# A change to a kernel

A Trainium2 kernel in raw Bass. Each change is traced through the code before it is run; then its result is given, and at the end why.

## The inputs

From the reference program:

~~~python
kernel_name = 'mk_gnn_resnorm_d4_gnn_r64_b6b0af'
~~~

The reference program's inputs, by name, type and shape:

~~~text
x: float32 [100000, 64]
src: int32 [25000]
dst: int32 [25000]
edge_attr_64: float32 [25000, 64]
edge_weight1: float32 [25000, 1]
L0_gnn_W1: float32 [64, 128]
L0_gnn_b1: float32 [128]
L0_gnn_W2: float32 [128, 64]
L0_gnn_b2: float32 [64]
L1_gnn_W_full: float32 [192, 128]
L1_gnn_b_full: float32 [128]
L1_gnn_bn1_g: float32 [128]
L1_gnn_bn1_b: float32 [128]
L1_gnn_bn2_g: float32 [64]
L1_gnn_bn2_b: float32 [64]
L2_gnn_W: float32 [64, 64]
L2_gnn_b: float32 [64]
L2_gnn_gamma: float32 [64]
L2_gnn_beta: float32 [64]
L3_gnn_W1: float32 [64, 64]
L3_gnn_b1: float32 [64]
L3_gnn_W2: float32 [64, 64]
L3_gnn_b2: float32 [64]
~~~

## The kernel

This version passes the check below. Parts that the changes do not touch are left out, as marked.

~~~python
import numpy as np
import concourse.bass as bass
import concourse.mybir as mybir
from contextlib import ExitStack
F32 = mybir.dt.float32
I32 = mybir.dt.int32
ALU = mybir.AluOpType
ACT = mybir.ActivationFunctionType
NODES, EDGES, D, HID = 100000, 25000, 64, 128
COLS = 500
PACK = 2 * COLS
TILE = 125
TILES = PACK // TILE
NODE_CHUNKS = NODES // PACK
BLOCKS = EDGES // PACK
NODE2_EARLY = 32
CHUNK_BUFFERS = 11
NAT = 100
# ... lines 19 to 24 left out
    def wait(self, eng, sem, value):
        eng.wait_ge(sem, value)
        if not isinstance(value, int) and id(eng) in self.passed:
            eng.sem_inc(self.passed[id(eng)], 1)
# ... lines 29 to 32 left out
class Phase:
    def __init__(self, sems, chunks, steps, dmas, slots=4):
        self.chunks, self.sems, self.steps, self.dmas = chunks, sems, steps, dmas
        self.slots = slots
# ... lines 37 to 51 left out
    def in_slot(self, u):
        return (self.chunks + self.slots - 1 - u) // self.slots
    def at(self, i, u):
        return self.slots * i + u
    def s(self, name):
        return self.sems.sem[name]
    def wait(self, eng, step, n, part=None):
        q = self.steps[step]
        part = q if part is None else part
        self.sems.wait(eng, self.s(step), self.base[step] + n * q + part)
    def free(self, eng, step, i, u):
        if not (isinstance(i, int) and i == 0):
            self.wait(eng, step, self.at(i, u) - self.slots)
    def landed(self, eng, dma, i, u):
        slot = f"{dma}{u}"
        self.sems.wait(eng, self.s(slot), self.base[slot] + (i + 1) * (16 * self.dmas[dma]))
    def stored(self, eng, dma, i, u):
        if not (isinstance(i, int) and i == 0):
            slot = f"{dma}{u}"
            self.sems.wait(eng, self.s(slot), self.base[slot] + i * (16 * self.dmas[dma]))
    def all_done(self, eng):
        for sem, value in self.ends:
            if value:
                eng.wait_ge(sem, value)
def in_groups(eng, P, body):
    body(0, range(P.slots))
    if P.chunks // P.slots > 1:
        with eng.Fori(1, P.chunks // P.slots) as i:
# ... lines 80 to 85 stand in the diff
        return nc.dram_tensor(name, list(shape), F32).ap()
    XDR, XSR = dram("xdr", BLOCKS, TILE, 512), dram("xsr", BLOCKS, TILE, 512)
    SLOTS = dram("slots", NODES, 4)
    XE = dram("xe", 2 * BLOCKS, 128, COLS)
# ... lines 90 to 94 left out
    X2D, X2S, HD = (dram(n, BLOCKS, 128, COLS) for n in ("x2d", "x2s", "hd"))
# ... lines 96 to 102 left out
    with ctx:
# ... lines 104 to 107 left out
        bank = [ctx.enter_context(nc.psum_tensor(f"bank{k}", [128, 512], F32)) for k in range(8)]
        ident, J, C, HALF = (sb(n, [128, 128]) for n in ("ident", "J", "C", "HALF"))
        MATS = ["w1a", "w1b", "w2a", "w2b", "w2ca", "w2cb", "srcf", "dstf", "nbrf", "srcc", "dstc",
                "nbrc", "wl2", "w31", "w32"]
        mats = sb("mats", [128, len(MATS), 128])
        M = {n: mats[:, k, :] for k, n in enumerate(MATS)}
# ... lines 114 to 118 left out
        K = {n: cols[:, k:k + 1] for k, n in enumerate(CN)}
# ... lines 120 to 133 left out
        def buffers(names, rows=()):
# ... lines 135 to 145 left out
        rows_in_all = sb("rows_in", [TILE, 2, 4, TILES, D])
        rows_in = [rows_in_all[:, k] for k in (0, 1)]
# ... lines 148 to 150 left out
        carry = sb("carry", [128, 1])
# ... lines 152 to 155 left out
        part, rank = sb("part", [TILE, PER]), sb("rank", [TILE, PER])
# ... lines 157 to 165 left out
        stats = {n: sb(f"stats_{n}", [128, k, 6]) for n, k in
# ... lines 167 to 172 left out
        LN = {"y": 1, "sq": 1, "var": 1, "lnv": 1, "rstd": 1, "out": 1}
        P_node0 = Phase(sems, NODE_CHUNKS, {"hid": 1, "relu0": 1, "relu1": 1, **LN}, {"ld": 1, "st": 1})
        P_e0 = Phase(sems, BLOCKS, {"tr": 1, "evs": 1, "evd": 1, "msg": 1, "scan": 4, "vec": 3, "hid": 1,
                                    "relu0": 1, "relu1": 1, "g": 1, "out": 1, "row": 1, "evrow": 1},
                     {"ld": 4, "st": 4})
        P_node0e = Phase(sems, 2 * BLOCKS, {"hid": 1, "relu0": 1, "relu1": 1, "g": 1, "evs": 1, **LN},
                         {"ld": 1, "st": 2})
        P_e1 = Phase(sems, BLOCKS, {"tr": 1, "msg": 2, "scan": 4, "vec": 3, **LN, "row": 1, "evrow": 1},
                     {"ld": 6, "st": 2})
        P_e2 = Phase(sems, BLOCKS, {"tr": 1, "evs": 1, "msg": 2, "vec": 1, "scan": 4, "t": 1, "evf": 1,
                                    "evc": 1, "bnf": 1, "bnc": 1}, {"ld": 7, "st": 4})
        P_e3 = Phase(sems, BLOCKS, {"act": 3, "msg": 2, **SIG, "vec": 2, "scan": 4, "out": 1, "bnf": 1}, {"ld": 4, "st": 1})
        P_e4 = Phase(sems, BLOCKS, {"msg": 1, "vec": 2, "act": 3, **LN, "row": 1, "evrow": 1}, {"ld": 2, "st": 2})
        P_node1 = Phase(sems, NODE_CHUNKS, {"vec": 2, "act": 3, **LN, "h": 1, "bnf": 1}, {"ld": 1, "st": 1})
        P_node1e = Phase(sems, 2 * BLOCKS, {"vec": 2, "act": 3, **LN}, {"ld": 1, "st": 1})
        P_e5 = Phase(sems, BLOCKS, {"tr": 1, "msg": 2, "scan": 4, "vec": 1, "h": 1, "evs": 1, "mask": 2,
# ... lines 189 to 193 left out
        P_node2 = Phase(sems, NODE2_EARLY, NODE2, {"ld": 1, "st": 1})
        P_e7 = Phase(sems, BLOCKS, {"tr": 1, "msg": 2, "hid": 1, "evs": 1, "evd": 1, "relu0": 1, "vec": 4,
                                    "scan": 4, "relu1": 1, "g": 1, "h": 1, "act": 1, "out": 1, "row": 1,
                                    "evrow": 1}, {"ld": 5, "st": 3})
        P_node2b = Phase(sems, NODE_CHUNKS - NODE2_EARLY, NODE2, {"ld": 1, "st": 1})
        P_e8 = Phase(sems, BLOCKS, {"tr": 1, "msg": 3, "scan": 4, "vec": 2, **SIG, "add": 1,
                                    **LN, "row": 1, "evrow": 1}, {"ld": 6})
# ... lines 201 to 233 left out
        for P in (P_node0, P_node0e, P_e4, P_node1, P_node1e, P_e6, P_e6s, P_node2, P_node2b):
            P.B = nodes
        P_e0.B = buffers(("o1", "o2", "a", "e", "f g b", "c", "d", "o0"), ROW_SETS["e0"][1])
        P_e1.B = buffers(("in0 a", "in1", "in2", "e f b c", "d", "g", "o0"), ROW_SETS["e1"][1])
        P_e2.B = buffers(("in0", "in1 b", "a", "o3", "o0", "o1", "o2"), ROW_SETS["e2"][1])
        P_e3.B = buffers(("in0", "in1", "e g h", "f in3 in4", "g2 a", "b c d", "o1", "o0"), ROW_SETS["e3"][1])
        P_e5.B = buffers(("in0", "in1", "in2", "o0", "e b", "o1", "f", "g"), ROW_SETS["e3"][1])
        P_e7.B = buffers(("in0 a", "in1", "b g", "c f in4 in3 h o0", "d", "e", "o1"), ROW_SETS["e7"][1])
        P_e8.B = buffers(("in0 a g o1 e", "in1", "in2", "b h c in3 in4 f", "d", "g2", "o0"), ROW_SETS["e8"][1])
        block = ctx.enter_context(nc.Block())
        @block.sync
        def _(sp):
# ... lines 246 to 304 left out
                      .then_inc(s_meta, 16)
                sp.wait_ge(s_rank, SORT_END)
                sp.sem_inc(s_ea, 16)
            with sp.Else():
                sp.dma_start(EA_S[1:1 + EDGES, :], ea_in).then_inc(s_ea, 16)
            sp.wait_ge(s_setup, SETUP_ROWS)
            store_factors(((11, "w"), (4, "same"), (6, "more"), (10, "dinv")))
            def run(P, load, store, before=None):
                if before:
                    before()
                last = P.in_slot(0)
                def slots(i):
                    return range(min(P.slots, P.chunks - i * P.slots))
                def loads(i, us):
                    for u in us:
                        for dst, src in load(i, u):
                            sp.dma_start(dst, src).then_inc(P.s(f"ld{u}"), 16)
                def stores(i, us):
                    for u in us:
                        for dst, src in store(i, u):
                            sp.dma_start(dst, src).then_inc(P.s(f"st{u}"), 16)
                loads(0, slots(0))
                loads(1, slots(1))
                stores(0, slots(0))
                if last - 2 > 1:
                    with sp.Fori(1, last - 2) as i:
                        loads(i + 1, slots(0))
                        stores(i, slots(0))
                loads(last - 1, slots(last - 1))
                stores(last - 2, slots(0))
                stores(last - 1, slots(last - 1))
            def load(i, u):
                P_node0.free(sp, "y", i, u)
                yield P_node0.B["in0"][:, u, :], xt[P_node0.at(i, u), :, :]
            def store(i, u):
                P_node0.wait(sp, "out", P_node0.at(i, u))
                yield X1[P_node0.at(i, u), :, :], P_node0.B["o0"][:, u, :]
            run(P_node0, load, store)
# ... lines 343 to 347 left out
            def load(i, u):
                n = P_e0.at(i, u)
                P_e0.free(sp, "out", i, u)
                gathered(sp, "xs", i, u)
                yield rows_in[0][:, u, :, :].rearrange("p t f -> p (t f)"), XSR[n, :, :]
                yield rows_in[1][:, u, :, :].rearrange("p t f -> p (t f)"), XDR[n, :, :]
                yield from factors(P_e0, "e0", u, n)
            def store(i, u):
# ... lines 356 to 370 left out
            def load(i, u):
                P_node0e.free(sp, "y", i, u)
                yield P_node0e.B["in0"][:, u, :], XE[P_node0e.at(i, u), :, :]
            def store(i, u):
                P_node0e.wait(sp, "evs", P_node0e.at(i, u))
                yield GU[P_node0e.at(i, u), :, :], P_node0e.B["o1"][:, u, :]
                P_node0e.wait(sp, "out", P_node0e.at(i, u))
                yield X1[P_node0e.at(i, u) + NODE_CHUNKS, :, :], P_node0e.B["o0"][:, u, :]
            run(P_node0e, load, store)
            P_node0e.all_done(sp)
            def load(i, u):
# ... lines 382 to 389 left out
            def store(i, u):
                n = P_e1.at(i, u)
                P_e1.wait(sp, "out", n)
                yield X1D[n, :, :], P_e1.B["o0"][:, u, :]
                P_e1.wait(sp, "evrow", n)
                yield table(1, n), flat(u)
# ... lines 396 to 398 left out
            def load(i, u):
# ... lines 400 to 410 left out
            def store(i, u):
# ... lines 412 to 423 left out
            def load(i, u):
                n = P_e3.at(i, u)
                P_e3.free(sp, "out", i, u)
                yield P_e3.B["in0"][:, u, :], TF[n, :, :]
                yield P_e3.B["in1"][:, u, :], TC[n, :, :]
                yield from factors(P_e3, "e3", u, n)
            def store(i, u):
                P_e3.wait(sp, "out", P_e3.at(i, u))
                yield UPD[P_e3.at(i, u), :, :], P_e3.B["o0"][:, u, :]
            run(P_e3, load, store)
            P_e3.all_done(sp)
            def load(i, u):
                P_e4.free(sp, "out", i, u)
                yield P_e4.B["in0"][:, u, :], X1F[P_e4.at(i, u), :, :]
                yield P_e4.B["in1"][:, u, :], UPD[P_e4.at(i, u), :, :]
            def store(i, u):
                P_e4.wait(sp, "out", P_e4.at(i, u))
                yield X2D[P_e4.at(i, u), :, :], P_e4.B["o0"][:, u, :]
                P_e4.wait(sp, "evrow", P_e4.at(i, u))
                yield table(2, P_e4.at(i, u)), flat(u)
            run(P_e4, load, store)
            P_e4.all_done(sp)
            def load(i, u):
                P_node1.free(sp, "out", i, u)
                yield P_node1.B["in0"][:, u, :], X1[P_node1.at(i, u), :, :]
            def store(i, u):
                P_node1.wait(sp, "out", P_node1.at(i, u))
                yield X2[P_node1.at(i, u), :, :], P_node1.B["o0"][:, u, :]
            run(P_node1, load, store)
            P_node1.all_done(sp)
            def load(i, u):
                P_node1e.free(sp, "out", i, u)
                yield P_node1e.B["in0"][:, u, :], X1[P_node1e.at(i, u) + NODE_CHUNKS, :, :]
            def store(i, u):
                P_node1e.wait(sp, "out", P_node1e.at(i, u))
                yield X2[P_node1e.at(i, u) + NODE_CHUNKS, :, :], P_node1e.B["o0"][:, u, :]
            run(P_node1e, load, store)
            P_node1e.all_done(sp)
            def load(i, u):
# ... lines 463 to 470 left out
            def store(i, u):
                n = P_e5.at(i, u)
                P_e5.wait(sp, "msg", n)
                yield X2S[n, :, :], P_e5.B["o0"][:, u, :]
                P_e5.wait(sp, "evs", n)
                yield HD[n, :, :], P_e5.B["o1"][:, u, :]
            run(P_e5, load, store)
            P_e5.all_done(sp)
            def load(i, u):
                P_e6.free(sp, "out", i, u)
                yield P_e6.B["in0"][:, u, :], HD[P_e6.at(i, u), :, :]
                yield P_e6.B["in1"][:, u, :], X2D[P_e6.at(i, u), :, :]
            def store(i, u):
                P_e6.wait(sp, "out", P_e6.at(i, u))
                yield X3D[P_e6.at(i, u), :, :], P_e6.B["o0"][:, u, :]
                P_e6.wait(sp, "evrow", P_e6.at(i, u))
                yield table(3, P_e6.at(i, u)), flat(u)
            run(P_e6, load, store)
            P_e6.all_done(sp)
            def load(i, u):
                P_e6s.free(sp, "out", i, u)
                yield P_e6s.B["in0"][:, u, :], X2S[P_e6s.at(i, u), :, :]
            def store(i, u):
                P_e6s.wait(sp, "out", P_e6s.at(i, u))
                yield X3S[P_e6s.at(i, u), :, :], P_e6s.B["o0"][:, u, :]
            run(P_e6s, load, store)
            P_e6s.all_done(sp)
            def node2(P, first):
                def load(i, u):
                    P.free(sp, "vec", i, u)
                    yield P.B["in0"][:, u, :], X2[P.at(i, u) + first, :, :]
                def store(i, u):
                    P.wait(sp, "evrow", P.at(i, u))
                    yield out.rearrange("(k p t) f -> k p (t f)", p=TILE, t=TILES)[P.at(i, u) + first, :, :], flat(u)
# ... lines 505 to 507 left out
            def load(i, u):
                n = P_e7.at(i, u)
                P_e7.free(sp, "out", i, u)
                gathered(sp, "ov3", i, u)
                yield rows_in[0][:, u, :, :].rearrange("p t f -> p (t f)"), OV[3][n, :, :]
                yield P_e7.B["in0"][:, u, :], X3S[n, :, :]
                yield P_e7.B["in1"][:, u, :], X3D[n, :, :]
                yield from factors(P_e7, "e7", u, n)
            def store(i, u):
                n = P_e7.at(i, u)
                P_e7.wait(sp, "act", n)
                yield QS[n, :, :], P_e7.B["o1"][:, u, :]
                P_e7.wait(sp, "out", n)
                yield QD[n, :, :], P_e7.B["o0"][:, u, :]
                P_e7.wait(sp, "evrow", n)
                yield table(4, n), flat(u)
# ... lines 524 to 539 left out
        def _(po):
# ... lines 541 to 579 left out
            def gather_pass(name, index, source, rows, bound, target, backwards=False):
                base = copies[0]
                skips = name.startswith("ov")
                def body(i, us):
                    pairs = [(half, us[2 * half:2 * half + 2]) for half in (0, 1) if us[2 * half:2 * half + 2]]
                    dst = grow if target is None else gat
# ... lines 586 to 670 left out
        def at_bank(P, u, k):
            return bank[8 // P.slots * u + k][:, 0:COLS]
        @block.tensor
        def _(pe):
            mm = nc.tensor.matmul
            def to_features(dst, rows):
                rows = rows.rearrange("p t f -> p (t f)")
                for j in range(4):
                    last = nc.tensor.transpose(dst[:, TILE * j:TILE * j + TILE], rows[:, 128 * j:128 * j + 128],
                                               ident[0:TILE, 0:TILE])
                return last
            def to_rows(dst, value):
                for j in range(4):
                    last = nc.tensor.transpose(dst[0:TILE, 128 * j:128 * j + 128], value[:, TILE * j:TILE * j + TILE],
                                               ident[:, :])
                return last
            def acc(dst, *pairs):
                for k, (w, v) in enumerate(pairs):
                    last = mm(dst, w, v, start=(k == 0), stop=(k == len(pairs) - 1))
                return last
            def one(dst, w, v):
                return mm(dst, w, v, start=True, stop=True)
            def hidden(P, u, buf):
                for h, name in enumerate(("w1a", "w1b")):
                    rows = slice(64 * h, 64 * h + 64)
                    last = one(at_bank(P, u, h), M[name][rows, :], P.B[buf][rows, u, :])
                return last
            def back(P, u, k, wa, wb, a, b, more=False):
                for h, name, buf in ((0, wa, a), (1, wb, b)):
                    rows = slice(64 * h, 64 * h + 64)
                    last = mm(at_bank(P, u, k)[rows, :], M[name][:, rows], P.B[buf][:, u, :], start=not more, stop=True)
# ... lines 702 to 711 left out
            for q, k in enumerate((1, 3, 5, 10)):
                for par in (0, 1):
                    last = one(bank[q][0:TILE, 128 * par:128 * par + NAT], nat[:, k, TILE * par:TILE * par + TILE],
# ... lines 715 to 740 left out
            def variance(P, i, u, k, sq="sq", var="var", lnv="lnv", buf="c"):
                P.free(pe, lnv, i, u)
                P.wait(pe, sq, P.at(i, u))
                one(at_bank(P, u, k), J[:, :], P.B[buf][:, u, :]).then_inc(P.s(var), 1)
            def rows_of(P, i, u, k, buf="o0", done="out"):
                P.free(pe, "evrow", i, u)
                P.wait(pe, done, P.at(i, u))
                to_rows(bank[8 // P.slots * u + k], P.B[buf][:, u, :]).then_inc(P.s("row"), 1)
            node0(P_node0, False)
            pe.wait_ge(s_info, PAIRS_OF_BLOCKS)
            for q, k in enumerate((1, 2)):
                for par in (0, 1):
                    last = one(bank[q][0:NAT, 128 * par:128 * par + TILE], src_info[:, par::2, k],
                               ident[0:TILE, 0:TILE])
            last.then_inc(s_pe_small, 1)
            pe.wait_ge(s_info, INFO_ROWS)
            def body(i, us):
                for u in us:
                    P_e0.landed(pe, "ld", i, u)
                    P_e0.free(pe, "evrow", i, u)
                    P_e0.free(pe, "out", i, u)
                    to_features(at_bank(P_e0, u, 0), rows_in[0][:, u])
                    to_features(at_bank(P_e0, u, 1), rows_in[1][:, u]).then_inc(P_e0.s("tr"), 1)
# ... lines 764 to 768 left out
                    P_e0.wait(pe, "relu1", P_e0.at(i, u))
                    back(P_e0, u, 0, "w2a", "w2b", "c", "d").then_inc(P_e0.s("g"), 1)
                for u in us:
                    rows_of(P_e0, i, u, 1)
# ... lines 773 to 810 stand in the diff
                one(bank[0][:, 0:2 * (k1 - k0)], HALF[:, :], mom[:, k0:k1, :].rearrange("p k c -> p (k c)"))\
                    .then_inc(s_pe_small, 1)
            halves_mean(STATS1, 0, 2)
            P_e3.all_done(pe)
            halves_mean(STATS2, 0, 1)
            pe.wait_ge(s_dv_small, STATS2B)
            one(bank[1][:, 0:1], C[:, :], K["t2"]).then_inc(s_pe_small, 1)
            def plain_ln(P, last=None, first=None):
                def body(i, us):
# ... lines 820 to 822 left out
                    for u in us:
                        P.free(pe, {"rows": "evrow", "h": "bnf", None: "out"}[last], i, u)
                        P.wait(pe, "vec", P.at(i, u))
                        one(at_bank(P, u, 0), C[:, :], P.B["c"][:, u, :]).then_inc(P.s("y"), 1)
                    for u in us:
                        variance(P, i, u, 1, buf="d")
                    for u in us:
                        if last == "rows":
                            rows_of(P, i, u, 0)
                        if last == "h":
                            P.wait(pe, "out", P.at(i, u))
                            one(at_bank(P, u, 0), M["wl2"], P.B["o0"][:, u, :]).then_inc(P.s("h"), 1)
                in_groups(pe, P, body)
                P.all_done(pe)
# ... lines 837 to 853 stand in the diff
            def first_h(P):
                def first(i, u):
                    P.landed(pe, "ld", i, u)
                    P.free(pe, "out", i, u)
                    one(at_bank(P, u, 0), M["wl2"], P.B["in0"][:, u, :]).then_inc(P.s("h"), 1)
                return first
            plain_ln(P_e6s, first=first_h(P_e6s))
            def node2(P):
                def body(i, us):
                    for u in us:
                        P.landed(pe, "ld", i, u)
                        P.free(pe, "evrow", i, u)
                        one(at_bank(P, u, 0), M["wl2"], P.B["in0"][:, u, :]).then_inc(P.s("h"), 1)
                    for u in us:
                        P.wait(pe, "vec", P.at(i, u))
                        one(at_bank(P, u, 1), C[:, :], P.B["b"][:, u, :]).then_inc(P.s("y"), 1)
# ... lines 870 to 930 left out
        def _(ac):
            act = nc.scalar.activation
            def square(P, i, u, k, bias, buf="c", y="y", sq="sq", var="var"):
                P.free(ac, var, i, u)
                P.wait(ac, y, P.at(i, u))
                act(P.B[buf][:, u, :], at_bank(P, u, k), ACT.Square, bias=bias).then_inc(P.s(sq), 1)
            def rstd(P, i, u, k, buf="g", var="var", lnv="lnv", name="rstd", read="out"):
                P.free(ac, read, i, u)
                P.wait(ac, var, P.at(i, u))
                act(P.B[buf][:, u, :], at_bank(P, u, k), ACT.Ln, bias=K["eps"]).then_inc(P.s(lnv), 1)
                P.wait(ac, lnv, P.at(i, u))
                act(P.B[buf][:, u, :], P.B[buf][:, u, :], ACT.Exp, scale=-0.5).then_inc(P.s(name), 1)
# ... lines 943 to 949 left out
            def rows_evac(P, i, u, k, stored=True):
                if stored:
                    P.stored(ac, "st", i, u)
                P.wait(ac, "row", P.at(i, u))
                act(rows_out[:, u, :, :].rearrange("p (h j) f -> p j h f", h=2),
                    bank[8 // P.slots * u + k][0:TILE, :].rearrange("p (j h f) -> p j h f", j=4, h=2), ACT.Copy)\
                    .then_inc(P.s("evrow"), 1)
# ... lines 957 to 988 left out
            act(nat[:, 10, :], nat[:, 7, :], ACT.Ln, bias=1.0).then_inc(s_setup, 1)
# ... lines 990 to 993 left out
            def body(i, us):
                for u in us:
                    P_e0.stored(ac, "st", i, u)
                    P_e0.wait(ac, "tr", P_e0.at(i, u))
                    act(P_e0.B["o1"][:, u, :], at_bank(P_e0, u, 0), ACT.Copy).then_inc(P_e0.s("evs"), 1)
                for u in us:
                    P_e0.free(ac, "g", i, u)
                    P_e0.wait(ac, "hid", P_e0.at(i, u))
                    act(P_e0.B["c"][:, u, :], at_bank(P_e0, u, 0), ACT.Relu, bias=K["b1"]).then_inc(P_e0.s("relu0"), 1)
                for u in us:
                    rows_evac(P_e0, i, u, 1)
# ... lines 1005 to 1030 stand in the diff
            ac.wait_ge(s_dv_small, STATS1B)
            def body(i, us):
                for u in us:
                    n = P_e3.at(i, u)
                    P_e3.landed(ac, "ld", i, u)
                    P_e3.free(ac, "vec", i, u)
                    act(P_e3.B["b"][:, u, :], P_e3.B["in1"][:, u, :], ACT.Abs, scale=K["s1c"], bias=K["t1c"]).then_inc(P_e3.s("act"), 1)
# ... lines 1038 to 1040 left out
                    act(P_e3.B["d"][:, u, :], P_e3.B["c"][:, u, :], ACT.Ln, bias=1.0).then_inc(P_e3.s("act"), 1)
# ... lines 1042 to 1048 left out
            def soft(P, source, ready, rows=None):
                def body(i, us):
                    for u in us:
# ... lines 1052 to 1054 left out
                        act(P.B["a"][:, u, :], P.B[source][:, u, :], ACT.Abs, bias=K["t2"]).then_inc(P.s("act"), 1)
# ... lines 1056 to 1058 left out
                        act(P.B["a"][:, u, :], P.B["a"][:, u, :], ACT.Ln, bias=1.0).then_inc(P.s("act"), 1)
                    for u in us:
                        square(P, i, u, 0, K["ct2"], "d")
                    for u in us:
                        rstd(P, i, u, 1)
                    if rows:
                        for u in us:
                            rows_evac(P, i, u, 0)
                in_groups(ac, P, body)
                P.all_done(ac)
# ... lines 1069 to 1080 stand in the diff
            def relu_bn(P, source, ready, rows=None):
                def body(i, us):
                    for u in us:
                        ready(i, u)
                        P.free(ac, "vec", i, u)
                        act(P.B["a"][:, u, :], source(u), ACT.Relu, scale=K["s3"], bias=K["t3"]).then_inc(P.s("act"), 1)
                    for u in us:
                        square(P, i, u, 0, 0.0, "d")
                    for u in us:
                        rstd(P, i, u, 1)
                    if rows:
                        for u in us:
                            rows_evac(P, i, u, 0)
# ... lines 1094 to 1154 left out
        def _(dv):
# ... lines 1156 to 1175 left out
            def sort_edges():
                done = [0]
# ... lines 1178 to 1286 left out
            const(v.tensor_copy(K["cb2"], bank[1][:, 0:1]))
            assert count[0] == CONST_END
            def own(P, step, n, ins, part=None):
                ins.then_inc(P.s(step), 1)
                P.wait(dv, step, n, part)
            def normed(P, i, u, ky, bias, out="o0", stored=True, rs="g"):
# ... lines 1293 to 1295 left out
                if bias is None:
                    ins = v.tensor_tensor(P.B[out][:, u, :], at_bank(P, u, ky), P.B[rs][:, u, :], ALU.mult)
                else:
                    ins = v.scalar_tensor_tensor(out=P.B[out][:, u, :], in0=at_bank(P, u, ky), scalar=bias,
# ... lines 1300 to 1334 left out
            def scan(P, n, u, out, same, msg):
                def part(k, ins):
                    own(P, "scan", n, ins, k)
                for h in (0, 1):
                    lo, hi = slice(64 * h, 64 * h + 64), slice(64 - 64 * h, 128 - 64 * h)
                    part(2 * h + 1, v.tensor_tensor_scan(out=out[lo, u, :], data0=same[lo, u, :], data1=msg[lo, u, :],
                                                         initial=carry[lo, 0:1], op0=ALU.mult, op1=ALU.add))
                    part(2 * h + 2, v.tensor_copy(carry[hi, 0:1], out[lo, u, COLS - 1:COLS]))
            def tt(out, a, b, op):
                return v.tensor_tensor(out, a, b, op)
            def body(i, us):
                for u in us:
# ... lines 1347 to 1357 left out
                    tt(P_e0.B["b"][:, u, :], P_e0.B["g"][:, u, :], P_e0.B["dinv"][:, u, :], ALU.mult).then_inc(P_e0.s("vec"), 1)
# ... lines 1359 to 1362 left out
                for u in us:
                    P_e0.wait(dv, "g", P_e0.at(i, u))
                    tt(P_e0.B["o0"][:, u, :], at_bank(P_e0, u, 0), P_e0.B["dinv"][:, u, :], ALU.mult).then_inc(P_e0.s("out"), 1)
            in_groups(dv, P_e0, body)
            P_e0.all_done(dv)
            def clear_carry(k):
                v.memset(carry[:, :], 0.0).then_inc(s_dconst, 1)
                dv.wait_ge(s_dconst, CONST_END + k)
            node0(P_node0e, True)
            clear_carry(1)
            def overlay(P, i, u, out):
                n = P.at(i, u)
                P.landed(dv, "ld", i, u)
# ... lines 1376 to 1417 stand in the diff
                ins.then_inc(s_dv_small, 1)
                small[0] += 1
                dv.wait_ge(s_dv_small, small[0])
            def moments(names):
                for k, name in enumerate(names):
                    sm(v.bn_aggr(mv[:, k, :], stats[name][:, :, :]))
# ... lines 1424 to 1427 left out
            def affine(mean, square, gain, shift, s, t):
                sm(v.tensor_tensor(K["tmp0"], mean, mean, ALU.mult))
                sm(v.tensor_tensor(K["tmp1"], square, K["tmp0"], ALU.subtract))
# ... lines 1431 to 1448 left out
                    own(P, "msg", n, v.tensor_scalar(P_e3.B["e"][:, u, :], P_e3.B["in1"][:, u, :], K["s1c"], K["t1c"],
                                                     ALU.mult, ALU.add), 1)
                    own(P, "msg", n, v.tensor_scalar(P_e3.B["f"][:, u, :], P_e3.B["in0"][:, u, :], K["s1f"], K["t1f"],
                                                     ALU.mult, ALU.add), 2)
# ... lines 1453 to 1459 left out
                    own(P, "vec", n, v.scalar_tensor_tensor(out=P_e3.B["g"][:, u, :], in0=P_e3.B["e"][:, u, :], scalar=0.0,
                                                            in1=P_e3.B["d"][:, u, :], op0=ALU.max, op1=ALU.add), 1)
# ... lines 1462 to 1489 left out
                    own(P, "vec", n, v.scalar_tensor_tensor(out=P.B["h"][:, u, :], in0=P.B["e"][:, u, :], scalar=K["nt2"],
                                                            in1=P.B["a"][:, u, :], op0=ALU.max, op1=ALU.add), 1)
# ... lines 1492 to 1497 left out
            def soft(P, stat):
                def body(i, us):
                    for u in us:
# ... lines 1501 to 1503 left out
                        own(P, "vec", n, v.scalar_tensor_tensor(out=P.B["h"][:, u, :], in0=P.B["in0"][:, u, :],
                                                                scalar=K["nt2"], in1=P.B["a"][:, u, :],
                                                                op0=ALU.max, op1=ALU.add), 1)
                        P.free(dv, "y", i, u)
                        tt(P.B["c"][:, u, :], P.B["h"][:, u, :], P.B["in0"][:, u, :], ALU.add).then_inc(P.s("vec"), 1)
                    for u in us:
                        if stat:
                            P.free(dv, "h", i, u)
                        normed(P, i, u, 0, K["ct2"])
                    if stat:
                        for u in us:
                            n = P.at(i, u)
                            P.wait(dv, "h", n)
                            v.bn_stats(stats["n"][:, bass.ds(n, 1), :], at_bank(P, u, 0)).then_inc(P.s("bnf"), 1)
                in_groups(dv, P, body)
                P.all_done(dv)
# ... lines 1520 to 1542 stand in the diff
            dv.wait_ge(s_pe_small, 8)
            sm(v.tensor_copy(hold[:, 0:6], bank[0][:, 0:6]))
            sm(v.tensor_tensor(hold[:, 2:4], hold[:, 2:4], hold[:, 4:6], ALU.subtract))
            sm(v.scalar_tensor_tensor(out=hold[:, 6:8], in0=hold[:, 2:4], scalar=float(EDGES) / NODES,
                                      in1=hold[:, 0:2], op0=ALU.mult, op1=ALU.add))
# ... lines 1548 to 1553 left out
            def relu_bn(P, x2):
                def body(i, us):
                    for u in us:
                        P.landed(dv, "ld", i, u)
                        P.free(dv, "y", i, u)
                        P.wait(dv, "act", P.at(i, u))
                        tt(P.B["c"][:, u, :], P.B["a"][:, u, :], P.B[x2][:, u, :], ALU.add).then_inc(P.s("vec"), 1)
                    for u in us:
                        normed(P, i, u, 0, None)
# ... lines 1563 to 1615 left out
                    v.scalar_tensor_tensor(out=P.B["o0"][:, u, :], in0=at_bank(P, u, 0), scalar=K["b32"], in1=P.B["dinv"][:, u, :],
                                           op0=ALU.add, op1=ALU.mult).then_inc(P.s("out"), 1)
# ... lines 1618 to 1642 left out
KEYS, PER = 5000, EDGES // TILE
# ... lines 1644 to 1691 left out
~~~

## The check

Each version is built for the chip and then run in the instruction-level simulator with its race detector on. The run must end, and the outputs must be finite and agree with the reference within bounds. A version can fail by a data race, a semaphore race, a deadlock, NaN or inf, wrong values, a read of memory that it has not written, or a refusal by the build. The simulator fills memory that was never written with NaN and refuses most reads of bytes that still belong to an earlier tile.

## Change 1, to the kernel above

~~~diff
--- before.py
+++ after.py
@@ -80,6 +80,24 @@
             body(i, range(P.slots))
     if P.chunks % P.slots:
         body(P.chunks // P.slots, range(P.chunks % P.slots))
+def in_turn(eng, P, stages):
+    groups, rest = P.chunks // 4, P.chunks % 4
+    def turns(i, before, slots):
+        for u in slots:
+            for lag, stage in stages:
+                if u - lag >= 0:
+                    stage(i, u - lag)
+                elif before is not None:
+                    stage(before, u - lag + 4)
+    turns(0, None, range(4))
+    turns(1, 0, range(4))
+    with eng.Fori(2, groups) as i:
+        turns(i, i - 1, range(4))
+    turns(groups, groups - 1, range(rest))
+    for u in range(rest, rest + max(lag for lag, _ in stages)):
+        for lag, stage in stages:
+            if u - lag < rest and lag:
+                stage(*((groups, u - lag) if u - lag >= 0 else (groups - 1, u - lag + 4)))
 def gnn(nc, xt, x, src_in, dstp, ea_in, ew, w1, w2, w2t, b1, b2, wf, bf, g1, be1, g2, be2,
         wl2, bl2, g3, be3, w31t, b31, w32t, b32, out):
     def dram(name, *shape):
@@ -773,38 +791,36 @@
             in_groups(pe, P_e0, body)
             P_e0.all_done(pe)
             node0(P_node0e, True)
-            def body(i, us):
-                for u in us:
-                    P_e1.landed(pe, "ld", i, u)
-                    P_e1.free(pe, "lnv", i, u)
-                    to_features(at_bank(P_e1, u, 0), rows_in[0][:, u]).then_inc(P_e1.s("tr"), 1)
-                for u in us:
-                    P_e1.free(pe, "evrow", i, u)
-                    P_e1.wait(pe, "vec", P_e1.at(i, u))
-                    one(at_bank(P_e1, u, 1), C[:, :], P_e1.B["c"][:, u, :]).then_inc(P_e1.s("y"), 1)
-                for u in us:
-                    variance(P_e1, i, u, 0, buf="d")
-                for u in us:
-                    rows_of(P_e1, i, u, 1)
-            in_groups(pe, P_e1, body)
+            def tr(i, u):
+                P_e1.landed(pe, "ld", i, u)
+                P_e1.free(pe, "lnv", i, u)
+                to_features(at_bank(P_e1, u, 0), rows_in[0][:, u]).then_inc(P_e1.s("tr"), 1)
+            def y(i, u):
+                P_e1.free(pe, "evrow", i, u)
+                P_e1.wait(pe, "vec", P_e1.at(i, u))
+                one(at_bank(P_e1, u, 1), C[:, :], P_e1.B["c"][:, u, :]).then_inc(P_e1.s("y"), 1)
+            def var(i, u):
+                variance(P_e1, i, u, 0, buf="d")
+            def rows(i, u):
+                rows_of(P_e1, i, u, 1)
+            in_turn(pe, P_e1, [(0, tr), (1, y), (1, var), (2, rows)])
             P_e1.all_done(pe)
-            def body(i, us):
-                for u in us:
-                    P_e2.landed(pe, "ld", i, u)
-                    P_e2.free(pe, "evf", i, u)
-                    P_e2.free(pe, "evc", i, u)
-                    to_features(at_bank(P_e2, u, 0), rows_in[0][:, u])
-                    to_features(at_bank(P_e2, u, 1), rows_in[1][:, u]).then_inc(P_e2.s("tr"), 1)
-                for u in us:
-                    n = P_e2.at(i, u)
-                    P_e2.wait(pe, "evs", n)
-                    P_e2.wait(pe, "msg", n)
-                    P_e2.wait(pe, "scan", n)
-                    for k, part in ((0, "f"), (1, "c")):
-                        last = acc(at_bank(P_e2, u, k), (M["src" + part], P_e2.B["o3"][:, u, :]), (M["dst" + part], P_e2.B["o0"][:, u, :]),
-                                   (M["nbr" + part], P_e2.B["a"][:, u, :]))
-                    last.then_inc(P_e2.s("t"), 1)
-            in_groups(pe, P_e2, body)
+            def tr(i, u):
+                P_e2.landed(pe, "ld", i, u)
+                P_e2.free(pe, "evf", i, u)
+                P_e2.free(pe, "evc", i, u)
+                to_features(at_bank(P_e2, u, 0), rows_in[0][:, u])
+                to_features(at_bank(P_e2, u, 1), rows_in[1][:, u]).then_inc(P_e2.s("tr"), 1)
+            def t(i, u):
+                n = P_e2.at(i, u)
+                P_e2.wait(pe, "evs", n)
+                P_e2.wait(pe, "msg", n)
+                P_e2.wait(pe, "scan", n)
+                for k, part in ((0, "f"), (1, "c")):
+                    last = acc(at_bank(P_e2, u, k), (M["src" + part], P_e2.B["o3"][:, u, :]), (M["dst" + part], P_e2.B["o0"][:, u, :]),
+                               (M["nbr" + part], P_e2.B["a"][:, u, :]))
+                last.then_inc(P_e2.s("t"), 1)
+            in_turn(pe, P_e2, [(0, tr), (1, t)])
             P_e2.all_done(pe)
             def halves_mean(want, k0, k1):
                 pe.wait_ge(s_dv_small, want)
@@ -837,17 +853,16 @@
             plain_ln(P_e4, "rows")
             plain_ln(P_node1, "h")
             plain_ln(P_node1e)
-            def body(i, us):
-                for u in us:
-                    P_e5.landed(pe, "ld", i, u)
-                    P_e5.free(pe, "evs", i, u)
-                    to_features(at_bank(P_e5, u, 0), rows_in[0][:, u]).then_inc(P_e5.s("tr"), 1)
-                for u in us:
-                    P_e5.free(pe, "mask", i, u)
-                    P_e5.wait(pe, "vec", P_e5.at(i, u))
-                    one(at_bank(P_e5, u, 0), M["wl2"], P_e5.B["b"][:, u, :])
-                    one(at_bank(P_e5, u, 1), M["wl2"], P_e5.B["in2"][:, u, :]).then_inc(P_e5.s("h"), 1)
-            in_groups(pe, P_e5, body)
+            def tr(i, u):
+                P_e5.landed(pe, "ld", i, u)
+                P_e5.free(pe, "evs", i, u)
+                to_features(at_bank(P_e5, u, 0), rows_in[0][:, u]).then_inc(P_e5.s("tr"), 1)
+            def h(i, u):
+                P_e5.free(pe, "mask", i, u)
+                P_e5.wait(pe, "vec", P_e5.at(i, u))
+                one(at_bank(P_e5, u, 0), M["wl2"], P_e5.B["b"][:, u, :])
+                one(at_bank(P_e5, u, 1), M["wl2"], P_e5.B["in2"][:, u, :]).then_inc(P_e5.s("h"), 1)
+            in_turn(pe, P_e5, [(0, tr), (1, h)])
             P_e5.all_done(pe)
             halves_mean(STATS3, 0, 3)
             plain_ln(P_e6, "rows")
@@ -1005,26 +1020,24 @@
             in_groups(ac, P_e0, body)
             P_e0.all_done(ac)
             node0(P_node0e, True)
-            def body(i, us):
-                for u in us:
-                    square(P_e1, i, u, 1, K["cb2"], "d")
-                for u in us:
-                    rstd(P_e1, i, u, 0)
-                for u in us:
-                    rows_evac(P_e1, i, u, 1)
-            in_groups(ac, P_e1, body)
+            def sq(i, u):
+                square(P_e1, i, u, 1, K["cb2"], "d")
+            def root(i, u):
+                rstd(P_e1, i, u, 0)
+            def evrow(i, u):
+                rows_evac(P_e1, i, u, 1)
+            in_turn(ac, P_e1, [(1, sq), (1, root), (2, evrow)])
             P_e1.all_done(ac)
-            def body(i, us):
-                for u in us:
-                    P_e2.free(ac, "t", i, u)
-                    P_e2.wait(ac, "tr", P_e2.at(i, u))
-                    act(P_e2.B["a"][:, u, :], at_bank(P_e2, u, 1), ACT.Copy).then_inc(P_e2.s("evs"), 1)
-                for u in us:
-                    P_e2.stored(ac, "st", i, u)
-                    P_e2.wait(ac, "t", P_e2.at(i, u))
-                    act(P_e2.B["o1"][:, u, :], at_bank(P_e2, u, 0), ACT.Identity, bias=K["bf"]).then_inc(P_e2.s("evf"), 1)
-                    act(P_e2.B["o2"][:, u, :], at_bank(P_e2, u, 1), ACT.Identity, bias=K["bc"]).then_inc(P_e2.s("evc"), 1)
-            in_groups(ac, P_e2, body)
+            def ea_rows(i, u):
+                P_e2.free(ac, "t", i, u)
+                P_e2.wait(ac, "tr", P_e2.at(i, u))
+                act(P_e2.B["a"][:, u, :], at_bank(P_e2, u, 1), ACT.Copy).then_inc(P_e2.s("evs"), 1)
+            def ev(i, u):
+                P_e2.stored(ac, "st", i, u)
+                P_e2.wait(ac, "t", P_e2.at(i, u))
+                act(P_e2.B["o1"][:, u, :], at_bank(P_e2, u, 0), ACT.Identity, bias=K["bf"]).then_inc(P_e2.s("evf"), 1)
+                act(P_e2.B["o2"][:, u, :], at_bank(P_e2, u, 1), ACT.Identity, bias=K["bc"]).then_inc(P_e2.s("evc"), 1)
+            in_turn(ac, P_e2, [(0, ea_rows), (1, ev)])
             P_e2.all_done(ac)
             small_rstd(STATS1 + 3, K["tmp1"])
             small_rstd(STATS1 + 8, K["tmp1"])
@@ -1069,12 +1082,11 @@
             soft(P_e4, "e", lambda i, u: P_e4.wait(ac, "msg", P_e4.at(i, u)), True)
             soft(P_node1, "in0", lambda i, u: P_node1.landed(ac, "ld", i, u))
             soft(P_node1e, "in0", lambda i, u: P_node1e.landed(ac, "ld", i, u))
-            def body(i, us):
-                for u in us:
-                    P_e5.stored(ac, "st", i, u)
-                    P_e5.wait(ac, "h", P_e5.at(i, u))
-                    act(P_e5.B["o1"][:, u, :], at_bank(P_e5, u, 0), ACT.Copy).then_inc(P_e5.s("evs"), 1)
-            in_groups(ac, P_e5, body)
+            def ev(i, u):
+                P_e5.stored(ac, "st", i, u)
+                P_e5.wait(ac, "h", P_e5.at(i, u))
+                act(P_e5.B["o1"][:, u, :], at_bank(P_e5, u, 0), ACT.Copy).then_inc(P_e5.s("evs"), 1)
+            in_turn(ac, P_e5, [(1, ev)])
             P_e5.all_done(ac)
             small_rstd(STATS3 + 5, K["tmp1"])
             ac.wait_ge(s_dv_small, STATS3B)
@@ -1376,42 +1388,39 @@
                 own(P, "msg", n, tt(P.B["in0"][:, u, :], P.B["in0"][:, u, :], P.B["keep"][:, u, :], ALU.mult), 1)
                 P.wait(dv, "tr", n)
                 own(P, "msg", n, tt(out[:, u, :], P.B["in0"][:, u, :], at_bank(P, u, 0), ALU.add), 2)
-            def body(i, us):
-                for u in us:
-                    n = P_e1.at(i, u)
-                    overlay(P_e1, i, u, P_e1.B["a"])
-                    P_e1.free(dv, "y", i, u)
-                    scan(P_e1, n, u, P_e1.B["e"], P_e1.B["same"], P_e1.B["a"])
-                    own(P_e1, "vec", n, tt(P_e1.B["f"][:, u, :], P_e1.B["e"][:, u, :], P_e1.B["in2"][:, u, :], ALU.add), 1)
-                    own(P_e1, "vec", n, tt(P_e1.B["b"][:, u, :], P_e1.B["f"][:, u, :], P_e1.B["dinv"][:, u, :], ALU.mult), 2)
-                    tt(P_e1.B["c"][:, u, :], P_e1.B["b"][:, u, :], P_e1.B["in1"][:, u, :], ALU.add).then_inc(P_e1.s("vec"), 1)
-                for u in us:
-                    normed(P_e1, i, u, 1, K["cb2"])
-            in_groups(dv, P_e1, body)
+            def sums(i, u):
+                n = P_e1.at(i, u)
+                overlay(P_e1, i, u, P_e1.B["a"])
+                P_e1.free(dv, "y", i, u)
+                scan(P_e1, n, u, P_e1.B["e"], P_e1.B["same"], P_e1.B["a"])
+                own(P_e1, "vec", n, tt(P_e1.B["f"][:, u, :], P_e1.B["e"][:, u, :], P_e1.B["in2"][:, u, :], ALU.add), 1)
+                own(P_e1, "vec", n, tt(P_e1.B["b"][:, u, :], P_e1.B["f"][:, u, :], P_e1.B["dinv"][:, u, :], ALU.mult), 2)
+                tt(P_e1.B["c"][:, u, :], P_e1.B["b"][:, u, :], P_e1.B["in1"][:, u, :], ALU.add).then_inc(P_e1.s("vec"), 1)
+            def out_rows(i, u):
+                normed(P_e1, i, u, 1, K["cb2"])
+            in_turn(dv, P_e1, [(0, sums), (1, out_rows)])
             P_e1.all_done(dv)
             clear_carry(2)
-            def body(i, us):
-                P = P_e2
-                for u in us:
-                    n = P_e2.at(i, u)
-                    P.stored(dv, "st", i, u)
-                    P.free(dv, "t", i, u)
-                    overlay(P, i, u, P_e2.B["o3"])
-                    own(P, "vec", n, v.scalar_tensor_tensor(out=P_e2.B["b"][:, u, :], in0=P_e2.B["more"][:, u, :], scalar=0.0,
-                                                            in1=P_e2.B["in1"][:, u, :], op0=ALU.is_equal, op1=ALU.mult))
-                    for q, h in enumerate((1, 0)):
-                        lo, hi = slice(64 * h, 64 * h + 64), slice(64 - 64 * h, 128 - 64 * h)
-                        own(P, "scan", n, v.tensor_tensor_scan(
-                            out=P_e2.B["o0"][lo, u, ::-1], data0=P_e2.B["more"][lo, u, ::-1], data1=P_e2.B["b"][lo, u, ::-1],
-                            initial=carry[lo, 0:1], op0=ALU.mult, op1=ALU.add), 2 * q + 1)
-                        own(P, "scan", n, v.tensor_copy(carry[hi, 0:1], P_e2.B["o0"][lo, u, 0:1]), 2 * q + 2)
-                for u in us:
-                    n = P_e2.at(i, u)
-                    P.wait(dv, "evf", n)
-                    v.bn_stats(stats["f"][:, bass.ds(n, 1), :], P_e2.B["o1"][:, u, :]).then_inc(P.s("bnf"), 1)
-                    P.wait(dv, "evc", n)
-                    v.bn_stats(stats["c"][:, bass.ds(n, 1), :], P_e2.B["o2"][:, u, :]).then_inc(P.s("bnc"), 1)
-            in_groups(dv, P_e2, body)
+            def sums(i, u, P=P_e2):
+                n = P_e2.at(i, u)
+                P.stored(dv, "st", i, u)
+                P.free(dv, "t", i, u)
+                overlay(P, i, u, P_e2.B["o3"])
+                own(P, "vec", n, v.scalar_tensor_tensor(out=P_e2.B["b"][:, u, :], in0=P_e2.B["more"][:, u, :], scalar=0.0,
+                                                        in1=P_e2.B["in1"][:, u, :], op0=ALU.is_equal, op1=ALU.mult))
+                for q, h in enumerate((1, 0)):
+                    lo, hi = slice(64 * h, 64 * h + 64), slice(64 - 64 * h, 128 - 64 * h)
+                    own(P, "scan", n, v.tensor_tensor_scan(
+                        out=P_e2.B["o0"][lo, u, ::-1], data0=P_e2.B["more"][lo, u, ::-1], data1=P_e2.B["b"][lo, u, ::-1],
+                        initial=carry[lo, 0:1], op0=ALU.mult, op1=ALU.add), 2 * q + 1)
+                    own(P, "scan", n, v.tensor_copy(carry[hi, 0:1], P_e2.B["o0"][lo, u, 0:1]), 2 * q + 2)
+            def bn(i, u, P=P_e2):
+                n = P_e2.at(i, u)
+                P.wait(dv, "evf", n)
+                v.bn_stats(stats["f"][:, bass.ds(n, 1), :], P_e2.B["o1"][:, u, :]).then_inc(P.s("bnf"), 1)
+                P.wait(dv, "evc", n)
+                v.bn_stats(stats["c"][:, bass.ds(n, 1), :], P_e2.B["o2"][:, u, :]).then_inc(P.s("bnc"), 1)
+            in_turn(dv, P_e2, [(0, sums), (2, bn)])
             P_e2.all_done(dv)
             small = [0]
             def sm(ins):
@@ -1520,23 +1529,21 @@
             soft(P_node1, True)
             soft(P_node1e, False)
             clear_carry(4)
-            def body(i, us):
-                P = P_e5
-                for u in us:
-                    n = P_e5.at(i, u)
-                    P.stored(dv, "st", i, u)
-                    overlay(P, i, u, P_e5.B["o0"])
-                    P.free(dv, "h", i, u)
-                    scan(P, n, u, P_e5.B["e"], P_e5.B["same"], P_e5.B["o0"])
-                    tt(P_e5.B["b"][:, u, :], P_e5.B["e"][:, u, :], P_e5.B["in1"][:, u, :], ALU.add).then_inc(P.s("vec"), 1)
-                for u in us:
-                    n = P_e5.at(i, u)
-                    P.wait(dv, "evs", n)
-                    for k, (buf, name, done) in enumerate((("f", "hd", "bnf"), ("g", "hu", "bnc"))):
-                        own(P, "mask", n, v.scalar_tensor_tensor(out=P_e5.B[buf][:, u, :], in0=P_e5.B["more"][:, u, :], scalar=0.0,
-                                                                 in1=(P_e5.B["o1"][:, u, :], at_bank(P_e5, u, 1))[k], op0=ALU.is_equal, op1=ALU.mult), k + 1)
-                        v.bn_stats(stats[name][:, bass.ds(n, 1), :], P_e5.B[buf][:, u, :]).then_inc(P.s(done), 1)
-            in_groups(dv, P_e5, body)
+            def sums(i, u, P=P_e5):
+                n = P_e5.at(i, u)
+                P.stored(dv, "st", i, u)
+                overlay(P, i, u, P_e5.B["o0"])
+                P.free(dv, "h", i, u)
+                scan(P, n, u, P_e5.B["e"], P_e5.B["same"], P_e5.B["o0"])
+                tt(P_e5.B["b"][:, u, :], P_e5.B["e"][:, u, :], P_e5.B["in1"][:, u, :], ALU.add).then_inc(P.s("vec"), 1)
+            def masked(i, u, P=P_e5):
+                n = P_e5.at(i, u)
+                P.wait(dv, "evs", n)
+                for k, (buf, name, done) in enumerate((("f", "hd", "bnf"), ("g", "hu", "bnc"))):
+                    own(P, "mask", n, v.scalar_tensor_tensor(out=P_e5.B[buf][:, u, :], in0=P_e5.B["more"][:, u, :], scalar=0.0,
+                                                             in1=(P_e5.B["o1"][:, u, :], at_bank(P_e5, u, 1))[k], op0=ALU.is_equal, op1=ALU.mult), k + 1)
+                    v.bn_stats(stats[name][:, bass.ds(n, 1), :], P_e5.B[buf][:, u, :]).then_inc(P.s(done), 1)
+            in_turn(dv, P_e5, [(0, sums), (1, masked)])
             P_e5.all_done(dv)
             moments(("n", "hd", "hu"))
             assert small[0] == STATS3, small
~~~

### Trace

1. Hunks in order.
 - `in_turn`: a new helper that runs stages per slot with a lag in slots; it touches no memory.
 - PE: e1 (banks 2u, 2u+1; tr, y, var, row), e2 (tr, t) and e5 (tr, h) move from per-group stage loops to per-slot turns.
 - ScalarE: e1 (buffers d, g, rows_out), e2 (a, o1, o2), e5 (o1), the last with lag 1 only.
 - VectorE: e1 (lags 0, 1), e2 (sums lag 0, bn lag 2), e5 (sums lag 0, masked lag 1).
 - Instructions and their waits look the same inside each stage. The sync engine's `run` is not altered.

2. Does `in_turn` visit each chunk once, in ascending order? BLOCKS = 25000 // 1000 = 25, so `groups, rest` = 6, 1.
 - With lag 1, turns(0, None) runs (0,0), (0,1), (0,2). turns(1, 0) runs (0,3), (1,0), (1,1), (1,2).
 - The loop covers i = 2..5. turns(6, 5, range(1)) runs (5,3). The tail u = 1 has 1 - 1 = 0 < 1 and runs (6,0).
 - With lag 2, the turn at (6,0) runs (5,2). Tail u = 1 gives -1, so (5,3); u = 2 gives 0, so (6,0). A lag-1 stage at u = 2 gives 1, not below 1, and is skipped. A lag-0 stage is skipped by `and lag`.
 - Each stage runs 25 times in order of n, so `base + n * q + part` still names the right increment.

3. Do two slots in flight share a bank? `bank[8 // P.slots * u + k]` gives banks 2u and 2u+1, so slot 3 uses 6 and 7, and slot 0 uses 0 and 1. They are disjoint. Within a slot in e1, `tr` frees on `lnv`, `y` waits on `vec` (after msg has read bank 2u), and `rows_of` waits on `out`. These chains are unchanged.

4. e1, the first wrap. VectorE issues sums(0,3), out_rows(0,2), then sums(1,0), out_rows(0,3).
 - sums(1,0) waits for `landed` of ld0, for `tr`, and for `free "y"` of (0,0). It has no `stored` wait.
 - PE at that turn: tr(1,0), y(0,3), var(0,3), rows(0,2). tr(1,0) needs lnv of (0,0), which ScalarE made at turn (0,1).
 - Sync must pass loads(1, 0..3) before stores(0, ...). The e1 load lines are left out. Even a free on "out" of (0,3) needs only sums(1,0), whose load was issued earlier, and root(0,3).
 - evrow(0,3) follows root(1,0) on ScalarE, and that needs y(1,0) at PE's next turn, which needs ld1 of group 1, already issued. No cycle appears.

5. e1 buffers: "e f b c" is one buffer. sums(1,0) rewrites it only after `P_e1.free(dv, "y", i, u)`, when PE has read c. "d" is guarded by `free(ac, var)` and "g" by `free(ac, read)` with read = "out". Closed by those lines.

6. e2: could bn at lag 2 read o1 after ScalarE overwrites it? ev(1,3) waits for t(1,3), which waits for scan(1,3). VectorE issues bn(0,3) at turn (1,1) and sums(1,3) at turn (1,3). The Trainium skill gives VectorE's queue as strict FIFO, so the read comes ahead of the scan that releases the write.

7. e2: sums(1,0) does wait `P.stored(dv, "st", i, u)`. The printed `run` issues `loads(0, ...)`, `loads(1, slots(1))`, then `stores(0, slots(0))`. So st0 of group 0 requires loads(1,3) to have passed its free wait for (0,3).
 - The load lines are left out. The loaded inputs (in0, in1/b, keep, more, rows_in) have their last visible reads in tr(0,3) and sums(0,3). A free on "t" would be met: PE's turn (1,0) does tr(1,0), then t(0,3), and t(0,3) needs only sums(0,3) and ea_rows(0,3), both earlier.
 - No printed read forces the load to wait for bn, which reads only o1 and o2. On the printed lines no cycle is shown here.

8. e5, the same question. The VectorE order over the first wrap is sums(0,0); sums(0,1), masked(0,0); sums(0,2), masked(0,1); sums(0,3), masked(0,2); then sums(1,0), masked(0,3).
 - sums(1,0) starts with `P.stored(dv, "st", i, u)`. With i = 1 that is not skipped: it waits for st0 at base + 1 * 32 (two stores of 16).
 - Those increments come from sync's store(0,0), which is issued after all of loads(1, range(4)).

9. What must load(1,3) of e5 wait for? Lines 463 to 470 are left out, but the reads are printed. masked(0,3) reads `in0=P_e5.B["more"][:, u, :]` with u = 3. "more" is not among the names handed to `buffers` for e5, so it comes from the row set `ROW_SETS["e3"][1]`. The printed e3 load fills that set per chunk with `factors(P_e3, "e3", u, n)`. Slot 3 serves chunk 3 and then chunk 7, so its "more" must be refilled.
 - An ordered refill must follow masked(0,3). Completion of `h` or `evs` of (0,3) does not cover that read, because masked begins after `evs`.
 - So load(1,3) waits on a step at or after masked(0,3): mask or bnc. Both of them are incremented by VectorE in that stage.

10. Could the earlier order have hidden this? In the removed body, VectorE ran masked for u = 0..3 before the next group's sums. So mask (0,3) was reached with no `stored` wait in between. Sync could then finish loads(1), issue stores(0), and release sums(1,0). The diff moves masked(0,3) behind sums(1,0).

11. Following it through:
 - Sync stands in loads(1,3), waiting for masked(0,3).
 - VectorE stands at sums(1,0), waiting for st0 of group 0.
 - store(0,0) sits behind loads(1,3) on sync.
 - PE passes tr(1,0) and h(0,3), and ScalarE passes ev(0,3), but neither touches st0 or mask.

 All three edges are program order or a semaphore wait, so no timing escapes. If instead the hidden load lacked such a wait, the refill of "more" would be unordered with masked's read, a race in the earlier version too, and that version passes.

12. Remaining places. ScalarE in e5 with only `(1, ev)` covers 25 chunks, as step 2 counts. h waits `free(pe, "mask")`, so masked(0,0) precedes h(1,0), and bank 2u+1 is safe. The e5 tail is never reached. The hidden part of `Sems.wait` that bumps `passed` cannot be judged from the printed lines.

13. Weighing: the e1 and e2 reorderings hold on the printed lines. The e5 cycle between sync's loads-before-stores order and VectorE's sums(1,0) before masked(0,3) would be met on every schedule, given the inferred mask wait in the omitted load. The forecast is a hang at the second group of e5.

Verdict before the run: it deadlocks (chance of passing: 7 in 100).

### Result

The version deadlocked.

~~~text
DeadlockException: Deadlock detected!
simulate(): machine quiescent with 13 timeline(s) still parked — deadlock:
  Core 0: DVE waits for SP, SP waits for DVE.
  The program has branches, so an instruction said to be still to come may never run.
  Core 0: DVE is stuck at I-17408 (EventSemaphore, just before kernel.py:1356): st0 (Sem113) is 2880 and must be >= 2912. SP I-2671 (DMACopy, kernel.py:343) would add 16, but comes 7 instructions after I-2663, where SP is stuck; 39 more instructions would add to it.
  Core 0: SP is stuck at I-2663 (EventSemaphore, just before kernel.py:339): mask (Sem137) is 6 and must be >= 8. DVE I-17425 (TensorScalarPtr, kernel.py:1543) would add 1, but comes 10 instructions after I-17408, where DVE is stuck; 19 more instructions would add to it.
  Core 0: PE is stuck at I-9392 (Matmult, kernel.py:710): vec (Sem122) is 579 and must be >= 580. DVE I-17423 (TensorTensor, kernel.py:1356) would add 1, but comes 9 instructions after I-17408, where DVE is stuck; 96 more instructions would add to it.
  Core 0: ACT is stuck at I-12724 (EventSemaphore, just before kernel.py:1088): st0 (Sem113) is 2880 and must be >= 2912. SP I-2671 (DMACopy, kernel.py:343) would add 16, but comes 7 instructions after I-2663, where SP is stuck; 39 more instructions would add to it.
  Core 0: PL is stuck at I-6521 (EventSemaphore, just after kernel.py:636): act (Sem131) is 600 and must be >= 625. ACT I-12806 (Activation, kernel.py:1098) would add 1, but comes 38 instructions after I-12724, where ACT is stuck; 42 more 
~~~

## Trying a fix

Steps 8 to 11 found it: DVE's `st0` at 2880 awaits 2912, the 32 of group 0's two stores; SP's `mask` at 6 awaits 8, chunk 3's second increment. A repair must run masked(0,3) before sums(1,0); dropping `stored` would unprotect `o0`.

~~~diff
--- before.py
+++ after.py
@@ -1544,5 +1544,5 @@
                                                              in1=(P_e5.B["o1"][:, u, :], at_bank(P_e5, u, 1))[k], op0=ALU.is_equal, op1=ALU.mult), k + 1)
                     v.bn_stats(stats[name][:, bass.ds(n, 1), :], P_e5.B[buf][:, u, :]).then_inc(P.s(done), 1)
-            in_turn(dv, P_e5, [(0, sums), (1, masked)])
+            in_turn(dv, P_e5, [(1, masked), (0, sums)])
             P_e5.all_done(dv)
             moments(("n", "hd", "hu"))
~~~

At each wrap VectorE now makes the last `mask` before its `stored` wait, so sync can finish the loads and issue the stores. The new wait on `evs` of (0,3) needs PE's tr(1,0) and h(0,3), and tr(1,0) needs a load held only by older chunks. Chunk counts and the tail stay the same. The residual risk is a fault in later phases, or a race in e1 or e2, that the hang hid. Chance of passing: 90 in 100.

The patched version passed the check.

The run confirms that with `[(1, masked), (0, sums)]` e5 and the later phases finish with right outputs; the patched version was not run on a chip. The patch cures the cycle but gives up the overlap of sums of one slot with h and ev of the slot before. "A repair must run masked(0,3) before sums(1,0)" is too strong: sync could issue store(0,0) before load(1,3). "Held only by older chunks" guesses at left-out loads.

## Why change 1 failed

The rule comes from the code and the message: program order plus semaphore waits that close a loop can never be met. A chip would hang too: the Trainium skill's page "Debugging Trainium Hangs" lists an unsatisfiable set of semaphore waits as a kernel-level cause (not run). Before the change the same `run` was safe, because VectorE finished `masked` for all four slots before the next group's `sums`.

The trace in hindsight. The forecast was right, by the true cause; steps 8 to 11 decide it.

Step 2 is false in "A lag-0 stage is skipped by `and lag`": at u = 1 the test `u - lag < rest` is 1 < 1, already false.

Step 12 is false in "The hidden part of `Sems.wait` that bumps `passed`": that bump is printed, `eng.sem_inc(self.passed[id(eng)], 1)`.

Step 9 inferred the left-out e5 load's wait from the refill of "more"; the message settles it as mask. Steps 4 and 7 also lean on left-out loads; the failing run got past e1 and e2 to e5, and the patched version passed with both reorderings in place, so no hang arose there.

To carry over. When stages of one engine are re-interleaved, list each wait that now precedes an older stage. Check that the engine that makes the awaited increment, here the DMA issuer with its loads before its stores, can reach it through all its own earlier waits without that older stage having run.
